# A change to a kernel

A Trainium2 kernel in raw Bass. Each change is traced through the code before it is run; then its result is given, and at the end why.

## The inputs

From the reference program:

~~~python
kernel_name = 'mk_rec_standalone_d1_rec_r8_9eeb9f'
~~~

The reference program's inputs, by name, type and shape:

~~~text
r_dx: float32 [512, 13]
r_sx: int32 [512, 26]
L0_rec_emb_table: float32 [26, 12500, 64]
L0_rec_att_w_W: float32 [64, 64]
L0_rec_att_w_b: float32 [64]
L0_rec_att_d_W: float32 [64, 1]
L0_rec_att_d_b: float32 [1]
L0_rec_bn_gamma: float32 [77]
L0_rec_bn_beta: float32 [77]
L0_rec_w1: float32 [77, 256]
L0_rec_b1: float32 [256]
L0_rec_w2: float32 [256, 128]
L0_rec_b2: float32 [128]
L0_rec_w3: float32 [128, 64]
L0_rec_b3: float32 [64]
L0_rec_wf: float32 [64, 1]
L0_rec_bf: float32 [1]
~~~

## The kernel

This version passes the check below. Parts that the changes do not touch are left out, as marked.

~~~python
import concourse.bass as bass
from concourse import mybir
from contextlib import ExitStack
F32 = mybir.dt.float32
I32 = mybir.dt.int32
ALU = mybir.AluOpType
ACT = mybir.ActivationFunctionType
AX = mybir.AxisListType
B, F, V, D, A, ND = 512, 26, 12500, 64, 64, 13
# ... lines 10 to 35 stand in the diff
        def sb(name, shape, dt=F32):
            return ctx.enter_context(nc.sbuf_tensor(name, shape, dt))
        def ps(name, shape):
            return ctx.enter_context(nc.psum_tensor(name, shape, F32))
        def sem(name):
            return ctx.enter_context(nc.semaphore(name))
        ident = sb("ident", [128, 128])
        att_w2 = sb("att_w2", [128, A])
        att_bias = sb("att_bias", [128, 1])
        att_d_slide = sb("att_d_slide", [128, 2 * (K - 1) + Q])
        score_bias = sb("score_bias", [128, 1])
        w1_sb = sb("w1_sb", [FEA, H1])
        w2_sb = sb("w2_sb", [128, H1 // 128, H2])
        w3_sb = sb("w3_sb", [H2, H3])
        wf_sb = sb("wf_sb", [H3, 1])
        b1_sb = sb("b1_sb", [128, H1 // 128])
        b2_sb = sb("b2_sb", [H2, 1])
        b3_sb = sb("b3_sb", [H3, 1])
        bf_sb = sb("bf_sb", [1, 1])
# ... lines 55 to 69 stand in the diff
        neg_max = sb("neg_max", [128, 2])
        expd = sb("expd", [128, NPAIR])
# ... lines 72 to 82 stand in the diff
        h1 = sb("h1", [128, H1 // 128, B])
        h2 = sb("h2", [H2, B])
        h3 = sb("h3", [H3, B])
        prob = sb("prob", [1, B])
        z_ps = ps("z_ps", [128, 4, 512])
        s_ps = ps("s_ps", [128, 512])
        g_ps = ps("g_ps", [128, 512])
        tr_ps = [ps(f"tr_ps{i}", [128, 512]) for i in range(2)]
        l2_ps, l3_ps = (g_ps, tr_ps[0]), (tr_ps[1], s_ps)
        sx_loaded = sem("sx_loaded")
        consts_made = sem("consts_made")
        zeros_made = sem("zeros_made")
        att_loaded = sem("att_loaded")
        dense_loaded = sem("dense_loaded")
# ... lines 97 to 103 stand in the diff
        z_ready = sem("z_ready")
        hid_ready = sem("hid_ready")
        scored = sem("scored")
        max_step = sem("max_step")
        exp_done = sem("exp_done")
        inv_done = sem("inv_done")
        skew_done = sem("skew_done")
# ... lines 111 to 117 stand in the diff
        dx_turned = sem("dx_turned")
        dx_ready = sem("dx_ready")
        feat_ready = sem("feat_ready")
        stats_done = sem("stats_done")
# ... lines 122 to 124 left out
        feat_n_ready = [sem(f"feat_n_ready{h}") for h in range(H)]
        l1_done = [sem(f"l1_done{h}") for h in range(H)]
        h1_ready = [[sem(f"h1_ready{h}{m}") for m in range(H1 // 128)] for h in range(H)]
        l2_done = [sem(f"l2_done{h}") for h in range(H)]
        h2_ready = [sem(f"h2_ready{h}") for h in range(H)]
        l3_done = [sem(f"l3_done{h}") for h in range(H)]
        h3_ready = [sem(f"h3_ready{h}") for h in range(H)]
# ... lines 132 to 168 stand in the diff
                sp.dma_start(att_bias[p:p + D, :], att_wb.rearrange("(a n) -> a n", n=1)).then_inc(att_loaded, 16)
            sp.wait_ge(zeros_made, 1)
            for h in range(H):
                p = h * D
                sp.dma_start(att_d_slide[p:p + D, 2 * (K - 1) + h:2 * (K - 1) + h + 1],
                             att_d).then_inc(att_loaded, 16)
            sp.dma_start(score_bias[:, :], att_db.partition_broadcast(128)).then_inc(att_loaded, 16)
            sp.dma_start(w1_sb[:, :], w1).then_inc(dense_loaded, 16)
            sp.dma_start(w2_sb[:, :, :], w2.rearrange("(m p) n -> p m n", p=128)).then_inc(dense_loaded, 16)
            sp.dma_start(w3_sb[:, :], w3).then_inc(dense_loaded, 16)
            sp.dma_start(wf_sb[:, :], wf).then_inc(dense_loaded, 16)
            for m in range(H1 // 128):
                sp.dma_start(b1_sb[:, m:m + 1],
                             b1[m * 128:(m + 1) * 128].rearrange("(p n) -> p n", n=1)).then_inc(dense_loaded, 16)
            sp.dma_start(b2_sb[:, :], b2.rearrange("(p n) -> p n", n=1)).then_inc(dense_loaded, 16)
            sp.dma_start(b3_sb[:, :], b3.rearrange("(p n) -> p n", n=1)).then_inc(dense_loaded, 16)
            sp.dma_start(bf_sb[:, :], bf.rearrange("(p n) -> p n", n=1)).then_inc(dense_loaded, 16)
# ... lines 186 to 236 stand in the diff
                    pe.wait_ge(prod_ready, (u + 1) * 2)
                if n >= 2:
                    pe.wait_ge(hid_ready, n - 1)
                cols = prod[:, u % PROD_RING, :, :].rearrange("p (k c) n -> p k (c n)", k=2)
                for h in range(H):
                    rows = slice(h * D, (h + 1) * D)
                    for kk in range(2):
# ... lines 244 to 277 stand in the diff
                        m = 4 * (n // 2 - lo) + 2 * h + n % 2
                        mm = nc.tensor.matmul(g_bank(q)[D * h:D * (h + 1), j * C * F:(j + 1) * C * F],
                                              emb[:, n, h, :],
# ... lines 281 to 328 stand in the diff
                for m in range(H1 // 128):
                    nc.tensor.matmul(z_ps[:, 2 * h + m, 0:BH], w1_sb[:, m * 128:(m + 1) * 128],
                                     feat_n[:, h * BH:(h + 1) * BH], start=True, stop=True).then_inc(l1_done[h], 1)
            for h in range(H):
                for m in range(H1 // 128):
                    pe.wait_ge(h1_ready[h][m], 1)
                    mm = nc.tensor.matmul(l2_ps[h][:, 0:BH], w2_sb[:, m, :], h1[:, m, h * BH:(h + 1) * BH],
                                          start=(m == 0), stop=(m == H1 // 128 - 1))
                mm.then_inc(l2_done[h], 1)
            for h in range(H):
                pe.wait_ge(h2_ready[h], 1)
                nc.tensor.matmul(l3_ps[h][0:H3, 0:BH], w3_sb[:, :], h2[:, h * BH:(h + 1) * BH],
                                 start=True, stop=True).then_inc(l3_done[h], 1)
            for h in range(H):
                pe.wait_ge(h3_ready[h], 1)
                nc.tensor.matmul(z_ps[0:1, h, 0:BH], wf_sb[:, :], h3[:, h * BH:(h + 1) * BH],
                                 start=True, stop=True).then_inc(logit_done[h], 1)
        @block.scalar
        def _(act):
            def spread(v):
# ... lines 349 to 356 stand in the diff
                    act.wait_ge(scored, u - (HID_RING - 1))
                act.wait_ge(z_ready, n + 1)
                nc.scalar.activation(hid[:, u % HID_RING, :, lo:lo + width],
                                     z_ps[:, 2 * (n % 2):2 * (n % 2) + 2, 0:width], ACT.Relu,
                                     bias=att_bias[:, :], scale=1.0).then_inc(hid_ready, 1)
            def exponentials(b):
                act.wait_ge(max_step, (b + 1) * 2)
                if b > 0:
# ... lines 365 to 390 stand in the diff
            def relu_bias(dst, src, bias, ready):
                nc.scalar.activation(dst, src, ACT.Relu, bias=bias, scale=1.0).then_inc(ready, 1)
            for h in range(H):
                act.wait_ge(l1_done[h], 1)
                relu_bias(h1[:, 0, h * BH:(h + 1) * BH], z_ps[:, 2 * h, 0:BH], b1_sb[:, 0:1], h1_ready[h][0])
            act.wait_ge(l2_done[1], 1)
            relu_bias(h2[:, BH:B], l2_ps[1][:, 0:BH], b2_sb[:, :], h2_ready[1])
            act.wait_ge(l3_done[1], 1)
# ... lines 399 to 431 stand in the diff
                left = bass.AP(t.tensor, t.offset, [list(t.ap)[0], [Q, X], [0, NDELTA], [1, F]])
                e = emb_t[:, v, :, :]
                right = bass.AP(e.tensor, e.offset + 1, [list(e.ap)[0], [FW, X], [1, NDELTA], [1, F]])
                slot = prod[:, v % PROD_RING, :, :]
                nc.vector.tensor_tensor(slot[:, :, 0:NFULL].rearrange("p x (s i) -> p x s i", i=F), left, right,
                                        ALU.mult).then_inc(prod_ready, 1)
                nc.vector.tensor_tensor(slot[:, :, NFULL:NPAIR],
                                        t[:, 0:X * Q].rearrange("p (x j) -> p x j", j=Q)[:, :, 0:F // 2],
                                        e[:, :, F // 2:F], ALU.mult).then_inc(prod_ready, 1)
            def maxima(b):
                dve.wait_ge(scored, BLOCKS[b][1])
                nc.vector.tensor_reduce(neg_max[:, 0:1], s_ps[:, 0:NPAIR], AX.X, ALU.max, negate=True).then_inc(max_step, 1)
                dve.wait_ge(max_step, b * 2 + 1)
                nc.vector.scalar_tensor_tensor(out=neg_max[:, 1:2], in0=neg_max[:, 0:1], scalar=score_bias[:, :],
                                               in1=score_bias[:, :], op0=ALU.subtract, op1=ALU.add).then_inc(max_step, 1)
            def weights(b):
                dve.wait_ge(exp_done, b + 1)
                nc.vector.reciprocal(denom[:, 1:2], denom[:, 0:1]).then_inc(inv_done, 1)
                dve.wait_ge(inv_done, b + 1)
                if b > 0:
                    dve.wait_ge(compact_ready, b)
                base = att_skew[:, :, :]
                part = list(base.ap)[0]
                full = bass.AP(base.tensor, base.offset + 1, [part, [1, NDELTA], [FW + 1, F]])
                half = bass.AP(base.tensor, base.offset + F // 2, [part, [FW + 1, F // 2]])
                nc.vector.tensor_scalar(full, expd[:, 0:NFULL].rearrange("p (s i) -> p s i", i=F),
# ... lines 458 to 467 stand in the diff
            def pooling(q):
# ... lines 469 to 486 stand in the diff
                dve.wait_ge(feat_ready, (t + 1) * H)
                for h in range(H):
# ... lines 489 to 526 stand in the diff
            nc.vector.reciprocal(bn_tmp[:, 1:2], bn_tmp[:, 0:1]).then_inc(bn_step, 1)
            dve.wait_ge(bn_step, 2)
            nc.vector.tensor_tensor(bn_tmp[:, 2:3], bn_tmp[:, 1:2], gamma_sb[:, :], ALU.mult).then_inc(bn_step, 1)
            nc.vector.tensor_scalar(bn_tmp[:, 3:4], bn_mv[:, 0:1], -1.0, None, ALU.mult).then_inc(neg_mean, 1)
            dve.wait_ge(neg_mean, 1)
            dve.wait_ge(bn_step, 3)
            nc.vector.scalar_tensor_tensor(out=bn_tmp[:, 4:5], in0=bn_tmp[:, 2:3], scalar=bn_tmp[:, 3:4],
                                           in1=beta_sb[:, :], op0=ALU.mult, op1=ALU.add).then_inc(bn_step, 1)
            dve.wait_ge(bn_step, 4)
            for h in range(H):
                nc.vector.tensor_scalar(feat_n[:, h * BH:(h + 1) * BH], feat[:, h * BH:(h + 1) * BH], bn_tmp[:, 2:3],
                                        bn_tmp[:, 4:5], ALU.mult, ALU.add).then_inc(feat_n_ready[h], 1)
            def relu_bias(dst, src, bias, ready):
                nc.vector.tensor_scalar(dst, src, bias, 0.0, ALU.add, ALU.max).then_inc(ready, 1)
            for h in range(H):
                dve.wait_ge(l1_done[h], 2)
                relu_bias(h1[:, 1, h * BH:(h + 1) * BH], z_ps[:, 2 * h + 1, 0:BH], b1_sb[:, 1:2], h1_ready[h][1])
            dve.wait_ge(l2_done[0], 1)
            relu_bias(h2[:, 0:BH], l2_ps[0][:, 0:BH], b2_sb[:, :], h2_ready[0])
            dve.wait_ge(l3_done[0], 1)
            relu_bias(h3[:, 0:BH], l3_ps[0][0:H3, 0:BH], b3_sb[:, :], h3_ready[0])
# ... lines 548 to 550 left out
def kernel(**inputs):
# ... lines 552 to 556 left out
    for name in _INS:
        a = np.ascontiguousarray(inputs[name])
        arrays[f"in_{name}"] = a
        args.append(nc.dram_tensor(f"in_{name}", a.shape, mybir.dt.from_np(a.dtype), kind="ExternalInput").ap())
    args.append(nc.dram_tensor("out_prob", (B,), F32, kind="ExternalOutput").ap())
# ... lines 562 to 564 left out
~~~

## The check

Each version is built for the chip and then run in the instruction-level simulator with its race detector on. The run must end, and the outputs must be finite and agree with the reference within bounds. A version can fail by a data race, a semaphore race, a deadlock, NaN or inf, wrong values, a read of memory that it has not written, or a refusal by the build. The simulator fills memory that was never written with NaN and refuses most reads of bytes that still belong to an earlier tile.

## Change 1, to the kernel above

~~~diff
--- before.py
+++ after.py
@@ -10,26 +10,43 @@
 H1, H2, H3 = 256, 128, 64
 FEA = D + ND
 EPS = 1e-5
-H, C, K, T = 2, 4, 16, 4
+H, C, K = 2, 4, 16
 BH = B // H
 Q = 32
 NDELTA = F // 2 - 1
 NFULL = NDELTA * F
 NPAIR = F * (F - 1) // 2
 FW = F + NDELTA
-NU = T * K // 2
+NS = 2
+KM = 26
+SPARE = Q - F
+EXTRA = KM * SPARE // F
+UM, UE = KM // 2, EXTRA // 2
+NU = NS * (UM + UE)
 X = 2 * C
 CS = NPAIR + 1
 UC = C * CS
 ROUNDS = ((0, 436), (436, 436), (872, 432))
 NR = len(ROUNDS)
 PROD_RING, HID_RING = 3, 2
-BLOCKS = ((0, 8), (8, 16), (16, 24), (24, 28), (28, 32))
+NG = NS * H * KM
+N_EXTRA = NS * H * C * EXTRA
+EXTRA_AT = (7, 13, 19, 25, 29, 31)
+MAIN_AT = tuple(v for v in range(NU) if v not in EXTRA_AT)
+NEEDS = tuple(s * UM + ((x + 1) * 2 * F - 1) // (2 * SPARE) for s in range(NS) for x in range(UE))
+BLOCKS = ((0, 6), (6, 12), (12, 18), (18, 24), (24, 28), (28, 32))
 LAST = len(BLOCKS) - 1
+NPOS = NU // 2
 NQ = NU // 2
-BATCH = 2 * 2 * C
-FIRST_ROWS = 32
-assert T * K * H * C == B and C * Q == 128 and H * D == 128 and NFULL + F // 2 == NPAIR
+BATCH = 2 * X
+GROUP_A = 224
+assert NU * X * H == B and C * Q == 128 and H * D == 128 and NFULL + F // 2 == NPAIR
+assert EXTRA * F == KM * SPARE and N_EXTRA + NG * C == B
+def column(v):
+    if v in EXTRA_AT:
+        n = EXTRA_AT.index(v)
+        return X * n if n < 4 else GROUP_A + 16 + X * (n - 4)
+    return 4 * X + X * MAIN_AT.index(v)
 def afm_kernel(nc, dx, sx, table, att_w, att_wb, att_d, att_db, gamma, beta,
                w1, b1, w2, b2, w3, b3, wf, bf, out):
     with ExitStack() as ctx:
@@ -55,15 +72,18 @@
         gamma_sb = sb("gamma_sb", [FEA, 1])
         beta_sb = sb("beta_sb", [FEA, 1])
         eps_sb = sb("eps_sb", [FEA, 1])
-        dx_rows = sb("dx_rows", [128, T, FEA])
-        sx_raw = sb("sx_raw", [128, C, F], I32)
-        field_base = sb("field_base", [128, F], I32)
-        sx_wrap = sb("sx_wrap", [128, C, F])
-        sx_pos = sb("sx_pos", [128, C, F])
-        sx_clip = sb("sx_clip", [128, C, F])
-        rows_f = sb("rows_f", [128, C, Q])
-        rows_all = sb("rows_all", [128, 128], I32)
-        emb = sb("emb", [128, T * K, H, D])
+        dx_rows = sb("dx_rows", [128, 2 * H, FEA])
+        sx_raw = sb("sx_raw", [NG, C, Q], I32)
+        field_flat = sb("field_flat", [1, EXTRA, F], I32)
+        field_base = sb("field_base", [128, Q], I32)
+        sx_wrap = sb("sx_wrap", [NG, C, Q])
+        sx_pos = sb("sx_pos", [NG, C, Q])
+        sx_clip = sb("sx_clip", [NG, C, Q])
+        rows_f = sb("rows_f", [NG, C, Q])
+        rows_all = sb("rows_all", [128, NG], I32)
+        emb = sb("emb", [128, 2 * NU, H, D])
+        extra_t = sb("extra_t", [128, NS, C, KM * SPARE])
+        extra_stage = sb("extra_stage", [128, 2, C, Q])
         emb_t = sb("emb_t", [128, NU, X, FW])
         prod = sb("prod", [128, PROD_RING, X, CS])
         hid = sb("hid", [128, HID_RING, H, UC])
@@ -72,11 +92,12 @@
         denom = sb("denom", [128, 2])
         att_skew = sb("att_skew", [128, F, FW])
         att_compact = sb("att_compact", [128, Q, F])
+        att_last = sb("att_last", [128, F, Q])
         att_diag = sb("att_diag", [128, 2, Q, C, F])
-        pooled_i = sb("pooled_i", [128, 2, BATCH, F])
+        pooled_i = sb("pooled_i", [128, 2 * BATCH, F])
         pooled = sb("pooled", [128, BH])
         feat = sb("feat", [FEA, B])
-        bn_raw = sb("bn_raw", [FEA, T * H, 6])
+        bn_raw = sb("bn_raw", [FEA, 2 * H, 6])
         bn_mv = sb("bn_mv", [FEA, 2])
         bn_tmp = sb("bn_tmp", [FEA, 5])
         feat_n = sb("feat_n", [FEA, B])
@@ -97,7 +118,13 @@
         rows_step = sem("rows_step")
         rows_turned = sem("rows_turned")
         rows_ready = sem("rows_ready")
-        gathered = [sem(f"gathered{u}") for u in range(NU)]
+        base_made = sem("base_made")
+        base_loaded = sem("base_loaded")
+        gathered = [sem(f"gathered{m}") for m in range(NS * UM)]
+        extra_ready = sem("extra_ready")
+        staged = sem("staged")
+        unturned = sem("unturned")
+        rows_back = sem("rows_back")
         turned = sem("turned")
         emb_t_ready = sem("emb_t_ready")
         prod_ready = sem("prod_ready")
@@ -111,7 +138,6 @@
         fold_done = sem("fold_done")
         diag_ready = sem("diag_ready")
         compact_ready = sem("compact_ready")
-        spread_ready = sem("spread_ready")
         g_ready = sem("g_ready")
         g_used = sem("g_used")
         pooled_done = sem("pooled_done")
@@ -132,37 +158,47 @@
         logit_done = [sem(f"logit_done{h}") for h in range(H)]
         prob_ready = sem("prob_ready")
         stored = sem("stored")
-        WARM_GATHER, WARM_SOFTMAX, WARM_NORM = 12, 16, 18
-        N_ATT, N_DENSE = 16 * 7, 16 * 13
-        DX_AT = 2
-        TURN_AT = {1: (0, 1), 2: (1, 1), 30: (29, 1), 31: (30, 1)}
-        for v in range(3, 30):
-            TURN_AT[v] = (v - 1, 0)
-        def turns_at(u, place):
-            return [v for v in range(1, NU) if TURN_AT[v] == (u, place)]
-        def block_of(u):
-            return next(b for b, (lo, hi) in enumerate(BLOCKS) if lo <= u < hi)
-        def block_ended(u):
-            return next((b for b, (_, hi) in enumerate(BLOCKS) if hi == u), None)
-        POOL_AT = {}
-        for b in range(LAST):
-            lo, hi = BLOCKS[b]
-            for i, q in enumerate(range(lo // 2, hi // 2)):
-                POOL_AT.setdefault(hi + 4 + i if b < LAST - 1 else NU, []).append(q)
-        LAST_Q = BLOCKS[LAST][0] // 2
-        OWN_Q = BLOCKS[LAST - 1][0] // 2
-        G_BANK = {OWN_Q: tr_ps[0][:, :], OWN_Q + 1: tr_ps[1][:, :], LAST_Q: z_ps[:, 0, :], LAST_Q + 1: z_ps[:, 1, :]}
-        WARM_BANK = z_ps[:, 3, :]
+        WARM_GATHER, WARM_SOFTMAX, WARM_NORM = 12, 12, 18
+        N_ATT, N_DENSE = 16 * 7, 16 * (11 + 6 * H)
+        TURN_AT = {1: (0, "T"), 2: (0, "P"), 3: (0, "E"), 4: (1, "P"), 5: (1, "E"), 6: (2, "P"), 7: (2, "E")}
+        for v in range(8, NU):
+            TURN_AT[v] = (v // 2 - 1, "P" if v in EXTRA_AT else "T")
+        TURN_AT[NU - 1] = (NPOS - 2, "E")
+        UNTURN_AT = {v: (v // 2 - 1, "T") for v in EXTRA_AT}
+        UNTURN_AT[EXTRA_AT[0]], UNTURN_AT[NU - 1] = (2, "P"), (NPOS - 2, "P")
+        STAGE_AT = {v: (v // 2 - 2, "E") for v in EXTRA_AT}
+        STAGE_AT[NU - 1] = (NPOS - 2, "T")
+        DX_PAIR = 2
+        POOL_AT = {(6, "P"): [0], (7, "P"): [1], (8, "P"): [2], (9, "P"): [3], (10, "P"): [4], (11, "P"): [5],
+                   (12, "P"): [6], (13, "T"): [7], (13, "P"): [8], (14, "P"): [9], (15, "T"): [10], (15, "P"): [11]}
+        OWN_Q, LAST_Q = BLOCKS[LAST - 1][0] // 2, BLOCKS[LAST][0] // 2
+        G_BANK = {10: tr_ps[0][:, :], 12: tr_ps[1][:, :], 13: g_ps[:, :]}
+        WARM_BANK = tr_ps[0][:, :]
+        def at(table, p, place):
+            return [v for v in sorted(table) if table[v] == (p, place)]
+        def block_of(v):
+            return next(b for b, (lo, hi) in enumerate(BLOCKS) if lo <= v < hi)
+        def block_ended(p):
+            return next((b for b, (_, hi) in enumerate(BLOCKS) if hi == 2 * p), None)
         def g_bank(q):
             return G_BANK.get(q, g_ps[:, :])
-        def diag_piece(copy, b, c, half, ready):
-            part = 2 * (BLOCKS[b][1] - BLOCKS[b][0])
-            quad, m = slice(Q * c, Q * (c + 1)), slice(half * part, (half + 1) * part)
-            copy(att_diag[quad, b % 2, m, c, :], att_compact[quad, m, :]).then_inc(ready, 1)
+        def diag_piece(copy, b, c, ready):
+            quad, m = slice(Q * c, Q * c + F), 4 * (BLOCKS[b][1] - BLOCKS[b][0])
+            copy(att_diag[quad, b % 2, 0:m, c, :], att_compact[quad, 0:m, :]).then_inc(ready, 16)
+        def extra_sx(i):
+            rows = sx[i * C * EXTRA:(i + 1) * C * EXTRA, :].rearrange("(c e) f -> c (e f)", c=C)
+            return rows.rearrange("c (k q) -> k c q", q=SPARE)
         block = ctx.enter_context(nc.Block())
         @block.sync
         def _(sp):
-            sp.dma_start(sx_raw[:, :, :], sx.rearrange("(g c) f -> g c f", c=C)).then_inc(sx_loaded, 16)
+            sp.dma_start(sx_raw[:, :, 0:F], sx[N_EXTRA:B, :].rearrange("(g c) f -> g c f", c=C)).then_inc(sx_loaded, 16)
+            for i in range(2):
+                sp.dma_start(sx_raw[i * KM:(i + 1) * KM, :, F:Q], extra_sx(i)).then_inc(sx_loaded, 16)
+            sp.wait_ge(base_made, 1)
+            for i in range(NS * H):
+                sp.dma_start(field_base[i * KM:(i + 1) * KM, F:Q],
+                             field_flat[:, :, :].rearrange("a e f -> a (e f)").rearrange("a (k q) -> a k q", q=SPARE)
+                             ).then_inc(base_loaded, 16)
             for h in range(H):
                 p = h * D
                 sp.dma_start(att_w2[p:p + D, :], att_w).then_inc(att_loaded, 16)
@@ -186,51 +222,77 @@
             sp.dma_start(gamma_sb[:, :], gamma.rearrange("(p n) -> p n", n=1)).then_inc(dense_loaded, 16)
             sp.dma_start(beta_sb[:, :], beta.rearrange("(p n) -> p n", n=1)).then_inc(dense_loaded, 16)
             sp.wait_ge(zeros_made, 2)
-            for hh in range(2):
-                sp.dma_start(dx_rows[:, 2 * hh:2 * hh + 2, D:FEA],
-                             dx.rearrange("(t p) n -> p t n", p=128)[:, 2 * hh:2 * hh + 2, :]).then_inc(dense_loaded, 16)
-            for b in range(LAST):
+            for h in range(H):
+                for i, lo, hi in ((0, 0, 24), (1, 24, 32), (1, 240, 256)):
+                    first = 0 if lo != 240 else 2
+                    rows = dx[(i * H + h) * C * EXTRA:(i * H + h + 1) * C * EXTRA, :].rearrange("(c e) n -> e c n", c=C)
+                    sp.dma_start(dx_rows[lo % 128:lo % 128 + hi - lo, 2 * h + lo // 128, D:FEA],
+                                 rows[first:first + (hi - lo) // C, :, :]).then_inc(dense_loaded, 16)
+                for i, lo, hi in ((0, 32, 128), (0, 128, 136), (1, 136, 240)):
+                    row = N_EXTRA + (i * H + h) * KM * C + lo - (32, 136)[i]
+                    sp.dma_start(dx_rows[lo % 128:lo % 128 + hi - lo, 2 * h + lo // 128, D:FEA],
+                                 dx[row:row + hi - lo, :]).then_inc(dense_loaded, 16)
+            for b in range(LAST - 1):
                 sp.wait_ge(compact_ready, b + 1)
                 if b == 0:
-                    sp.wait_ge(zeros_made, 5)
+                    sp.wait_ge(zeros_made, 6)
                 elif b > 1:
                     sp.wait_ge(g_ready, BLOCKS[b - 1][0] // 2)
-                used = 4 * (BLOCKS[b][1] - BLOCKS[b][0])
                 for c in range(C):
-                    quad = slice(Q * c, Q * (c + 1))
-                    sp.dma_start(att_diag[quad, b % 2, 0:used, c, :], att_compact[quad, 0:used, :]).then_inc(diag_ready, 16)
+                    diag_piece(sp.dma_start, b, c, diag_ready)
             sp.wait_ge(prob_ready, H)
-            sp.dma_start(out.rearrange("(a n) -> a n", a=1), prob[:, :]).then_inc(stored, 16)
-            sp.wait_ge(stored, 16)
+            p2 = prob[:, :].rearrange("a (h n) -> a h n", h=H)
+            main = out[N_EXTRA:B].rearrange("(a s h n) -> a s h n", a=1, s=NS, h=H)
+            for i, lo in ((0, 32), (1, 136)):
+                sp.dma_start(main[:, i], p2[:, :, lo:lo + KM * C]).then_inc(stored, 16)
+            extra = out[0:N_EXTRA].rearrange("(a s h c e) -> a s h e c", a=1, s=NS, h=H, c=C)
+            for h in range(H):
+                for i, first, lo, hi in ((0, 0, 0, 24), (1, 0, 24, 32), (1, 2, 240, 256)):
+                    sp.dma_start(extra[:, i, h, first:first + (hi - lo) // C, :],
+                                 p2[:, h, lo:hi].rearrange("a (e c) -> a e c", c=C),
+                                 allow_slow_non_contiguous=True).then_inc(stored, 16)
+            sp.wait_ge(stored, 16 * (NS + 3 * H))
         @block.gpsimd
         def _(pool):
-            nc.gpsimd.iota(field_base[:, :], pattern=[[V, F]], base=0, channel_multiplier=0).then_inc(consts_made, 1)
+            nc.gpsimd.iota(field_flat[:, :, :], pattern=[[0, EXTRA], [V, F]], base=0, channel_multiplier=0).then_inc(base_made, 1)
+            nc.gpsimd.iota(field_base[:, 0:F], pattern=[[V, F]], base=0, channel_multiplier=0).then_inc(consts_made, 1)
             nc.gpsimd.memset(ident[:, :], 0.0).then_inc(consts_made, 1)
             nc.gpsimd.memset(eps_sb[:, :], EPS).then_inc(consts_made, 1)
             pool.wait_ge(consts_made, 3)
             nc.gpsimd.affine_select(out=ident[:, :], in_=ident[:, :], compare_op=ALU.not_equal, fill=1.0,
                                     base=0, pattern=[[-1, 128]], channel_multiplier=1).then_inc(consts_made, 1)
-            for n in range(T * K):
-                for h in range(H):
-                    g = n * H + h
-                    if g == 0:
-                        pool.wait_ge(rows_ready, 1)
-                    elif g == FIRST_ROWS:
-                        pool.wait_ge(rows_ready, 2)
-                    nc.gpsimd.indirect_dma_start(
-                        emb[:, n, h, :], None, table.rearrange("f v d -> (f v) d"),
-                        bass.IndirectOffsetOnAxis(ap=rows_all[:, g:g + 1], axis=0),
-                    ).then_inc(gathered[n // 2], 16)
+            for m, v in enumerate(MAIN_AT):
+                for kk in range(2):
+                    for h in range(H):
+                        g = (m // UM * H + h) * KM + 2 * (m % UM) + kk
+                        if (m, kk, h) == (0, 0, 0):
+                            pool.wait_ge(rows_ready, 1)
+                        elif (m, kk, h) == (UM, 0, 0):
+                            pool.wait_ge(rows_ready, 2)
+                        nc.gpsimd.indirect_dma_start(
+                            emb[:, 2 * v + kk, h, :], None, table.rearrange("f v d -> (f v) d"),
+                            bass.IndirectOffsetOnAxis(ap=rows_all[:, g:g + 1], axis=0),
+                        ).then_inc(gathered[m], 16)
         @block.tensor
         def _(pe):
             def turn(v):
-                pe.wait_ge(gathered[v], 2 * H * 16)
+                if v in EXTRA_AT:
+                    pe.wait_ge(rows_back, EXTRA_AT.index(v) + 1)
+                else:
+                    pe.wait_ge(gathered[MAIN_AT.index(v)], 2 * H * 16)
                 if v >= 2:
                     pe.wait_ge(prod_ready, (v - 1) * 2)
                 for kk in range(2):
                     last = nc.tensor.transpose(tr_ps[v % 2][:, kk * 128:(kk + 1) * 128],
                                                emb[:, 2 * v + kk, :, :].rearrange("p h d -> p (h d)"), ident[:, :])
                 last.then_inc(turned, 1)
+            def unturn(v):
+                pe.wait_ge(staged, EXTRA_AT.index(v) + 1)
+                pe.wait_ge(prod_ready, (v - 1) * 2)
+                for kk in range(2):
+                    last = nc.tensor.transpose(tr_ps[v % 2][:, kk * 128:(kk + 1) * 128],
+                                               extra_stage[:, kk, :, :].rearrange("p c j -> p (c j)"), ident[:, :])
+                last.then_inc(unturned, 1)
             def hidden(u, r):
                 n, (lo, width) = u * NR + r, ROUNDS[r]
                 if r == 0:
@@ -244,34 +306,32 @@
                         mm = nc.tensor.matmul(z_ps[kk * A:(kk + 1) * A, 2 * (n % 2) + h, 0:width], att_w2[rows, :],
                                               cols[rows, kk, lo:lo + width], start=True, stop=True)
                 mm.then_inc(z_ready, 1)
-            def scores(u, h):
+            def scores(u):
                 b = block_of(u)
                 lo, hi = BLOCKS[b]
-                if h == 0:
-                    pe.wait_ge(hid_ready, (u + 1) * NR)
-                    if u == lo and b > 0:
-                        pe.wait_ge(exp_done, b)
-                w = 2 * (u - lo) + h
-                for c in range(C):
-                    mm = nc.tensor.matmul(s_ps[Q * c:Q * (c + 1), 0:NPAIR],
-                                          att_d_slide[:, 2 * (K - 1 - w):2 * (K - 1 - w) + Q],
-                                          hid[:, u % HID_RING, h, c * CS:c * CS + NPAIR],
-                                          start=(u == lo and h == 0), stop=(u == hi - 1 and h == 1))
-                if h == 1:
-                    mm.then_inc(scored, 1)
+                pe.wait_ge(hid_ready, (u + 1) * NR)
+                if u == lo and b > 0:
+                    pe.wait_ge(exp_done, b)
+                for h in range(H):
+                    w = 2 * (u - lo) + h
+                    for c in range(C):
+                        mm = nc.tensor.matmul(s_ps[Q * c:Q * (c + 1), 0:NPAIR],
+                                              att_d_slide[:, 2 * (K - 1 - w):2 * (K - 1 - w) + Q],
+                                              hid[:, u % HID_RING, h, c * CS:c * CS + NPAIR],
+                                              start=(u == lo and h == 0), stop=(u == hi - 1 and h == 1))
+                mm.then_inc(scored, 1)
             def pool_batch(q):
                 b = block_of(2 * q)
                 lo = BLOCKS[b][0]
-                if b == LAST:
-                    pe.wait_ge(spread_ready, 2 * C)
-                else:
-                    pe.wait_ge(diag_ready, (b + 1) * 16 * C)
+                pe.wait_ge(diag_ready, (b + 1) * 16 * C)
                 if q == 0:
                     pe.wait_ge(dx_ready, 1)
-                elif q < OWN_Q:
-                    pe.wait_ge(g_used, q)
-                elif q < LAST_Q:
+                elif q == 10:
+                    pe.wait_ge(prod_ready, (NU - 1) * 2)
+                elif q == 12:
                     pe.wait_ge(prod_ready, NU * 2)
+                else:
+                    pe.wait_ge(g_used, {11: 10, 13: 12}.get(q, q))
                 for j in range(4):
                     n = 4 * q + j
                     for h in range(H):
@@ -281,48 +341,64 @@
                                               att_diag[:, b % 2, m, :, :].rearrange("p c i -> p (c i)"),
                                               start=True, stop=True)
                 mm.then_inc(g_ready, 1)
+            def pool_last():
+                lo, hi = BLOCKS[LAST]
+                pe.wait_ge(compact_ready, LAST + 1)
+                for n in range(2 * lo, 2 * hi):
+                    for h in range(H):
+                        m = 4 * (n // 2 - lo) + 2 * h + n % 2
+                        for c in range(C):
+                            j = (n - 2 * lo) * F
+                            mm = nc.tensor.matmul(z_ps[D * h:D * (h + 1), c, j:j + F], emb[Q * c:Q * c + F, n, h, :],
+                                                  att_last[Q * c:Q * c + F, :, m], start=True, stop=True)
+                mm.then_inc(g_ready, 1)
             def turn_dx():
                 pe.wait_ge(dense_loaded, N_DENSE)
-                for t in range(T):
+                for t in range(2 * H):
                     mm = nc.tensor.transpose(g_ps[0:FEA, t * 128:(t + 1) * 128], dx_rows[:, t, :], ident[:, :])
                 mm.then_inc(dx_turned, 1)
             def keep_warm(n, bank):
                 for _ in range(n):
                     nc.tensor.matmul(bank[:, 0:128], ident[:, :], ident[:, :], start=True, stop=True)
+            def at_place(p, place):
+                for v in at(TURN_AT, p, place):
+                    if UNTURN_AT.get(v) == (p, place):
+                        unturn(v)
+                    turn(v)
+                for v in at(UNTURN_AT, p, place):
+                    if TURN_AT[v] != (p, place):
+                        unturn(v)
+                for q in POOL_AT.get((p, place), ()):
+                    pool_batch(q)
             pe.wait_ge(consts_made, 4)
-            pe.wait_ge(rows_step, 5)
-            nc.tensor.transpose(tr_ps[1][:, 0:128], rows_f[:, :, :].rearrange("p c j -> p (c j)"),
-                                ident[:, :]).then_inc(rows_turned, 1)
+            pe.wait_ge(rows_step, 4)
+            nc.tensor.transpose(tr_ps[1][:, 0:NG], rows_f[:, :, :].rearrange("p c j -> p (c j)"),
+                                ident[0:NG, 0:NG]).then_inc(rows_turned, 1)
             keep_warm(WARM_GATHER, z_ps[:, 0, :])
             pe.wait_ge(rows_ready, 2)
             turn(0)
             pe.wait_ge(att_loaded, N_ATT)
-            for u in range(NU):
-                late = u > 0 and block_ended(u) is None and u - 1 in [lo for lo, _ in BLOCKS]
-                for v in turns_at(u, 0):
-                    turn(v)
+            for p in range(NPOS):
+                u = 2 * p
                 hidden(u, 0)
-                for v in turns_at(u, 1):
-                    turn(v)
-                if u > 0 and not late:
-                    scores(u - 1, 0)
                 hidden(u, 1)
                 if u > 0:
-                    scores(u - 1, 0 if late else 1)
+                    scores(u - 1)
+                at_place(p, "T")
                 hidden(u, 2)
-                if late:
-                    scores(u - 1, 1)
-                if u == DX_AT:
+                hidden(u + 1, 0)
+                at_place(p, "P")
+                if p == DX_PAIR:
                     turn_dx()
-                for q in POOL_AT.get(u, ()):
-                    pool_batch(q)
-            scores(NU - 1, 0)
-            scores(NU - 1, 1)
-            for q in POOL_AT[NU]:
+                hidden(u + 1, 1)
+                hidden(u + 1, 2)
+                scores(u)
+                at_place(p, "E")
+            scores(NU - 1)
+            for q in range(OWN_Q, LAST_Q):
                 pool_batch(q)
             keep_warm(WARM_SOFTMAX, WARM_BANK)
-            for q in range(LAST_Q, NQ):
-                pool_batch(q)
+            pool_last()
             keep_warm(WARM_NORM, WARM_BANK)
             for h in range(H):
                 pe.wait_ge(feat_n_ready[h], 1)
@@ -349,8 +425,25 @@
                 act.wait_ge(turned, v + 1)
                 src = tr_ps[v % 2][:, 0:X * Q].rearrange("p (x j) -> p x j", j=Q)
                 dst = emb_t[:, v, :, :]
-                nc.scalar.copy(dst[:, :, 0:Q], src).then_inc(emb_t_ready, 1)
-                nc.scalar.copy(dst[:, :, Q:FW], src[:, :, Q - F:FW - F]).then_inc(emb_t_ready, 1)
+                nc.scalar.copy(dst[:, :, 0:F], src[:, :, 0:F]).then_inc(emb_t_ready, 1)
+                nc.scalar.copy(dst[:, :, F:FW], src[:, :, 0:FW - F]).then_inc(emb_t_ready, 1)
+            def spread_extra(v):
+                s, k = divmod(2 * MAIN_AT.index(v), KM)
+                src = tr_ps[v % 2][:, 0:X * Q].rearrange("p (k c j) -> p k c j", c=C, j=Q)[:, :, :, F:Q]
+                dst = extra_t[:, s, :, k * SPARE:(k + 2) * SPARE].rearrange("p c (k q) -> p k c q", q=SPARE)
+                nc.scalar.copy(dst, src).then_inc(extra_ready, 1)
+            def stage(v):
+                n = EXTRA_AT.index(v)
+                act.wait_ge(extra_ready, NEEDS[n] + 1)
+                if n > 0:
+                    act.wait_ge(unturned, n)
+                s, x = divmod(n, UE)
+                src = extra_t[:, s, :, 2 * x * F:2 * (x + 1) * F].rearrange("p c (k j) -> p k c j", j=F)
+                nc.scalar.copy(extra_stage[:, :, :, 0:F], src).then_inc(staged, 1)
+            def rows_again(v):
+                act.wait_ge(unturned, EXTRA_AT.index(v) + 1)
+                nc.scalar.copy(emb[:, 2 * v:2 * v + 2, :, :].rearrange("p k h d -> p (k h d)"),
+                               tr_ps[v % 2][:, 0:2 * 128]).then_inc(rows_back, 1)
             def relu(u, r):
                 n, (lo, width) = u * NR + r, ROUNDS[r]
                 if r == 0 and u >= HID_RING:
@@ -365,26 +458,39 @@
                     act.wait_ge(skew_done, b * 2)
                 nc.scalar.activation(expd[:, :], s_ps[:, 0:NPAIR], ACT.Exp, bias=neg_max[:, 1:2], scale=1.0,
                                      accum_out=denom[:, 0:1]).then_inc(exp_done, 1)
+            def at_place(p, place):
+                for v in at(TURN_AT, p, place):
+                    spread(v)
+                    if v not in EXTRA_AT:
+                        spread_extra(v)
+                for v in at(UNTURN_AT, p, place):
+                    rows_again(v)
+                for v in at(STAGE_AT, p, place):
+                    stage(v)
+            for i in range(2, NS * H):
+                act.dma_start(sx_raw[i * KM:(i + 1) * KM, :, F:Q], extra_sx(i)).then_inc(sx_loaded, 16)
             nc.scalar.preload_act_table(ACT.Exp)
+            act.wait_ge(zeros_made, 5)
             spread(0)
+            spread_extra(0)
             act.wait_ge(att_loaded, N_ATT)
-            for u in range(NU):
-                ended = block_ended(u - 1)
-                for v in turns_at(u, 0):
-                    spread(v)
+            for p in range(NPOS):
+                u = 2 * p
                 relu(u, 0)
-                for v in turns_at(u, 1):
-                    spread(v)
-                if ended is not None:
-                    exponentials(ended)
                 relu(u, 1)
+                at_place(p, "T")
+                if block_ended(p) is not None:
+                    exponentials(block_ended(p))
                 relu(u, 2)
+                relu(u + 1, 0)
+                at_place(p, "P")
+                relu(u + 1, 1)
+                relu(u + 1, 2)
+                at_place(p, "E")
+            act.wait_ge(compact_ready, LAST)
+            for c in range(C // 2):
+                diag_piece(nc.scalar.copy, LAST - 1, c, diag_ready)
             exponentials(LAST)
-            act.wait_ge(compact_ready, LAST + 1)
-            act.wait_ge(g_ready, OWN_Q)
-            for c in range(C // 2):
-                for half in range(2):
-                    diag_piece(nc.scalar.copy, LAST, c, half, spread_ready)
             act.wait_ge(bn_step, 1)
             nc.scalar.activation(bn_tmp[:, 0:1], bn_mv[:, 1:2], ACT.Sqrt, bias=eps_sb[:, :], scale=1.0).then_inc(std_done, 1)
             nc.scalar.preload_act_table(ACT.Sigmoid)
@@ -399,33 +505,34 @@
             relu_bias(h3[:, BH:B], l3_ps[1][0:H3, 0:BH], b3_sb[:, :], h3_ready[1])
             for h in range(H):
                 act.wait_ge(logit_done[h], 1)
-                nc.scalar.activation(prob[:, :].rearrange("a (n h c) -> a h n c", h=H, c=C)[:, h],
-                                     z_ps[0:1, h, 0:BH].rearrange("a (n c) -> a n c", c=C), ACT.Sigmoid,
+                nc.scalar.activation(prob[:, h * BH:(h + 1) * BH], z_ps[0:1, h, 0:BH], ACT.Sigmoid,
                                      bias=bf_sb[:, :], scale=1.0).then_inc(prob_ready, 1)
         @block.vector
         def _(dve):
             for tile in (att_d_slide[:, :], dx_rows[:, :, 0:D], att_skew[:, :, :]):
                 nc.vector.memset(tile, 0.0).then_inc(zeros_made, 1)
-            dve.wait_ge(sx_loaded, 16)
-            dve.wait_ge(consts_made, 1)
+            dve.wait_ge(sx_loaded, 16 * (1 + NS * H))
             nc.vector.tensor_scalar(sx_wrap[:, :, :], sx_raw[:, :, :], 0.0, float(V), ALU.is_lt, ALU.mult).then_inc(rows_step, 1)
             dve.wait_ge(rows_step, 1)
             nc.vector.tensor_tensor(sx_pos[:, :, :], sx_raw[:, :, :], sx_wrap[:, :, :], ALU.add).then_inc(rows_step, 1)
             dve.wait_ge(rows_step, 2)
             nc.vector.tensor_scalar(sx_clip[:, :, :], sx_pos[:, :, :], 0.0, float(V - 1), ALU.max, ALU.min).then_inc(rows_step, 1)
             dve.wait_ge(rows_step, 3)
-            base = field_base[:, :].rearrange("p (a f) -> p a f", a=1)
-            nc.vector.tensor_tensor(rows_f[:, :, 0:F], sx_clip[:, :, :], base.broadcast_to([128, C, F]),
+            dve.wait_ge(consts_made, 1)
+            dve.wait_ge(base_loaded, 16 * NS * H)
+            base = field_base[0:NG, :].rearrange("p (a j) -> p a j", a=1)
+            nc.vector.tensor_tensor(rows_f[:, :, :], sx_clip[:, :, :], base.broadcast_to([NG, C, Q]),
                                     ALU.add).then_inc(rows_step, 1)
-            nc.vector.tensor_tensor(rows_f[:, :, F:Q], sx_clip[:, :, 0:Q - F],
-                                    base[:, :, 0:Q - F].broadcast_to([128, C, Q - F]), ALU.add).then_inc(rows_step, 1)
             dve.wait_ge(rows_turned, 1)
-            nc.vector.tensor_copy(rows_all[:, 0:FIRST_ROWS], tr_ps[1][:, 0:FIRST_ROWS]).then_inc(rows_ready, 1)
-            nc.vector.tensor_copy(rows_all[:, FIRST_ROWS:128], tr_ps[1][:, FIRST_ROWS:128]).then_inc(rows_ready, 1)
+            nc.vector.tensor_copy(rows_all[:, 0:H * KM], tr_ps[1][:, 0:H * KM]).then_inc(rows_ready, 1)
+            nc.vector.tensor_copy(rows_all[:, H * KM:NG], tr_ps[1][:, H * KM:NG]).then_inc(rows_ready, 1)
             nc.vector.memset(prod[:, :, :, NPAIR:CS], 0.0).then_inc(zeros_made, 1)
+            nc.vector.memset(extra_stage[:, :, :, F:Q], 0.0).then_inc(zeros_made, 1)
             nc.vector.memset(att_diag[:, :, :, :, :], 0.0).then_inc(zeros_made, 1)
             def products(v):
                 dve.wait_ge(emb_t_ready, (v + 1) * 2)
+                if v not in EXTRA_AT:
+                    dve.wait_ge(extra_ready, MAIN_AT.index(v) + 1)
                 if v >= PROD_RING:
                     dve.wait_ge(z_ready, (v - PROD_RING + 1) * NR)
                 t = tr_ps[v % 2][:, :]
@@ -458,10 +565,13 @@
                                         denom[:, 1:2], None, ALU.mult).then_inc(skew_done, 1)
                 nc.vector.tensor_scalar(half, expd[:, NFULL:NPAIR], denom[:, 1:2], None, ALU.mult).then_inc(skew_done, 1)
                 dve.wait_ge(skew_done, (b + 1) * 2)
-                lo = Q - NDELTA
-                nc.vector.tensor_copy(att_skew[:, lo:F, Q - F:FW - F], att_skew[:, lo:F, Q:FW]).then_inc(fold_done, 1)
+                lo = F - NDELTA
+                nc.vector.tensor_copy(att_skew[:, lo:F, 0:FW - F], att_skew[:, lo:F, F:FW]).then_inc(fold_done, 1)
             def compact(b):
                 dve.wait_ge(fold_done, b + 1)
+                if b == LAST:
+                    nc.vector.transpose(att_last[:, :, :], att_skew[:, :, 0:Q]).then_inc(compact_ready, 1)
+                    return
                 if b > 0:
                     dve.wait_ge(diag_ready, b * 16 * C)
                 nc.vector.transpose(att_compact[:, :, :].rearrange("p m i -> p i m"), att_skew[:, :, 0:Q]).then_inc(compact_ready, 1)
@@ -469,18 +579,33 @@
                 dve.wait_ge(g_ready, q + 1)
                 if q >= 2:
                     dve.wait_ge(pooled_done, q - 1)
+                half = pooled_i[:, q % 2 * BATCH:(q % 2 + 1) * BATCH, :]
                 e = emb_t[:, 2 * q:2 * q + 2, :, 0:F].rearrange("p u x j -> p (u x) j")
-                nc.vector.tensor_tensor(pooled_i[:, q % 2, :, :],
-                                        g_bank(q)[:, 0:BATCH * F].rearrange("p (x i) -> p x i", i=F), e,
+                nc.vector.tensor_tensor(half, g_bank(q)[:, 0:BATCH * F].rearrange("p (x i) -> p x i", i=F), e,
                                         ALU.mult).then_inc(g_used, 1)
                 dve.wait_ge(g_used, q + 1)
-                nc.vector.tensor_reduce(pooled[:, q * BATCH:(q + 1) * BATCH], pooled_i[:, q % 2, :, :],
+                first, step = column(2 * q), column(2 * q + 1) - column(2 * q)
+                base = pooled[:, first:first + 1]
+                dst = bass.AP(base.tensor, base.offset, [list(base.ap)[0], [step, 2], [1, X]])
+                nc.vector.tensor_reduce(dst, half.rearrange("p (u x) i -> p u x i", x=X), AX.X, ALU.add).then_inc(pooled_done, 1)
+            def pooling_last():
+                lo, hi = BLOCKS[LAST]
+                dve.wait_ge(g_ready, LAST_Q + 1)
+                dve.wait_ge(pooled_done, LAST_Q)
+                nk = 2 * (hi - lo)
+                e = emb_t[:, lo:hi, :, 0:F].rearrange("p u (k c) j -> p (u k) c j", c=C)
+                g = z_ps[:, :, 0:nk * F].rearrange("p c (n i) -> p n c i", i=F)
+                nc.vector.tensor_tensor(pooled_i[:, :, :].rearrange("p (n c) i -> p n c i", c=C), g, e, ALU.mult).then_inc(g_used, 1)
+                dve.wait_ge(g_used, LAST_Q + 1)
+                base = pooled[:, GROUP_A:GROUP_A + 1]
+                dst = bass.AP(base.tensor, base.offset, [list(base.ap)[0], [X, 2], [2 * X, 2], [1, X]])
+                nc.vector.tensor_reduce(dst, pooled_i[:, :, :].rearrange("p (t w x) i -> p t w x i", t=2, x=X),
                                         AX.X, ALU.add).then_inc(pooled_done, 1)
             feat_h = feat[:, :].rearrange("p (h n) -> p h n", h=H)
-            GROUP = BH // T
+            GROUPS = ((0, GROUP_A), (GROUP_A, BH))
             def statistics(t):
-                dve.wait_ge(pooled_done, (t + 1) * NQ // T)
-                cols = slice(t * GROUP, (t + 1) * GROUP)
+                dve.wait_ge(pooled_done, LAST_Q + t)
+                cols = slice(*GROUPS[t])
                 for h in range(H):
                     nc.vector.tensor_copy(feat_h[0:D, h, cols], pooled[h * D:(h + 1) * D, cols]).then_inc(feat_ready, 1)
                 dve.wait_ge(dx_ready, 1)
@@ -489,38 +614,37 @@
                     nc.vector.bn_stats(bn_raw[:, t * H + h, :], feat_h[:, h, cols]).then_inc(stats_done, 1)
             dve.wait_ge(zeros_made, 4)
             products(0)
-            for u in range(NU):
-                for q in POOL_AT.get(u - 1, ()):
+            for p in range(NPOS):
+                for q in POOL_AT.get((p - 1, "P"), ()):
+                    if q != 9:
+                        pooling(q)
+                if block_ended(p) is not None:
+                    maxima(block_ended(p))
+                if block_ended(p - 1) is not None:
+                    weights(block_ended(p - 1))
+                    compact(block_ended(p - 1))
+                for q in POOL_AT.get((p, "T"), ()):
                     pooling(q)
-                    if q % (NQ // T) == NQ // T - 1:
-                        statistics(q // (NQ // T))
-                if u + 1 < NU:
-                    products(u + 1)
-                if u == DX_AT:
+                for v in [v for v in range(1, NU) if TURN_AT[v][0] == p]:
+                    if v == NU - 1:
+                        pooling(9)
+                    products(v)
+                if p == DX_PAIR:
                     dve.wait_ge(dx_turned, 1)
-                    nc.vector.tensor_copy(feat[D:FEA, :].rearrange("p (h n c) -> p h n c", h=H, c=C),
-                                          g_ps[D:FEA, :].rearrange("p (n h c) -> p h n c", h=H, c=C)).then_inc(dx_ready, 1)
-                if block_ended(u) is not None:
-                    maxima(block_ended(u))
-                if block_ended(u - 1) is not None:
-                    weights(block_ended(u - 1))
-                    compact(block_ended(u - 1))
-            for q in POOL_AT[NU - 1] + POOL_AT[NU]:
-                pooling(q)
-                if q % (NQ // T) == NQ // T - 1:
-                    statistics(q // (NQ // T))
+                    nc.vector.tensor_copy(feat[D:FEA, :], g_ps[D:FEA, :]).then_inc(dx_ready, 1)
+            for c in range(C // 2, C):
+                dve.wait_ge(compact_ready, LAST)
+                diag_piece(nc.vector.tensor_copy, LAST - 1, c, diag_ready)
+            pooling(11)
             maxima(LAST)
+            pooling(OWN_Q)
             weights(LAST)
             compact(LAST)
-            dve.wait_ge(compact_ready, LAST + 1)
-            dve.wait_ge(g_ready, OWN_Q)
-            for c in range(C // 2, C):
-                for half in range(2):
-                    diag_piece(nc.vector.tensor_copy, LAST, c, half, spread_ready)
-            for q in range(LAST_Q, NQ):
-                pooling(q)
-            statistics(T - 1)
-            dve.wait_ge(stats_done, T * H)
+            pooling(OWN_Q + 1)
+            statistics(0)
+            pooling_last()
+            statistics(1)
+            dve.wait_ge(stats_done, 2 * H)
             nc.vector.bn_aggr(bn_mv[:, :], bn_raw[:, :, :].rearrange("p t s -> p (t s)")).then_inc(bn_step, 1)
             dve.wait_ge(std_done, 1)
             dve.wait_ge(dense_loaded, N_DENSE)
~~~

### Trace

1. Hunks, in order.
- Constants: NS, KM, SPARE, EXTRA, MAIN_AT, EXTRA_AT, NEEDS, six BLOCKS, `column`.
- Tensors: 104-row index buffers, `field_flat`, `extra_t`, `extra_stage`, `att_last`, flattened `pooled_i`.
- Semaphores: `base_made`, `base_loaded`, `extra_ready`, `staged`, `unturned`, `rows_back`; `spread_ready` goes.
- Schedule tables: place T/P/E, G_BANK, `diag_piece` with increment 16.
- SP: index, dx and output DMAs permuted. Pool: second iota, new gather loop.
- PE: `unturn`, `pool_last`, paired loop. ACT: `spread_extra`, `stage`, `rows_again`.
- DVE: index arithmetic, fold, `pooling_last`, two statistics groups, new order.

2. Constants. EXTRA=26*6//26=6, UM=13, UE=3, NU=32, NG=104, N_EXTRA=96, and 96+104*4=512. NEEDS is 4, 8, 12, 17, 21, 25. Both asserts hold.

3. Index loading. `sx_loaded` gets 1+2 DMAs from SP and 2 from ACT, and DVE waits `16 * (1 + NS * H)`=80. `base_loaded` gets 4 and the wait is 64. Columns 0:26 of `field_base` come from an iota that is the first `consts_made` increment, and 26:32 from `field_flat` after `base_made`. All 32 columns of `rows_f` are thus written, and `rows_step` reaches the 4 that PE wants. The DMA from `field_flat` has shape [1,26,6] against [26,6]; counts agree at 156, and whether the builder compares ranks is not shown. The dx loads ([6,4,13] into [24,13]) have the same question.

4. Does a spare lane carry the right field? `extra_sx` gives lane (k,c,q) flat element 6k+q of six rows of 26, and `field_flat` is flattened the same way. `spread_extra` stores at k*6, and `stage` cuts at 2x*26. Row e=2x+k results, so the values match.

5. Is `extra_t` complete when `stage` reads it? n=0: needs main 4, v=4, spread at (1,"P"); stage(7) is at (1,"E"). Middle, n=2: main 12 is v=14 at (6,"T"); stage(19) at (7,"E"). Last, n=5: main 25 is v=30 at (14,"T"), before stage(31) within that place. Each also waits `extra_ready`. `extra_stage` columns 26:32 are zeroed before ACT passes `zeros_made` 5; reuse waits `unturned`.

6. tr_ps reuse. unturn(7) at (2,"P") waits `prod_ready` 12, so products(5) has read bank 1; products also waited `extra_ready`, so ACT's second read is finished. turn(7) at (2,"E") waits `rows_back`. For v=31: unturn at (14,"P") waits 60, products through 29; rows_again precedes turn at (14,"E"). No overlap between PE and a reader remains.

7. Can the loop block? hidden(2p) and hidden(2p+1) need turns 2p and 2p+1: p=0 has turn(1) at T before hidden(1,0); p=2 has 4 and 5 from p=1; p=15 has 30 and 31 from p=14. turn(2p+3) at T waits products(2p+1), which wants `z_ready` only through hidden(2p-2). At p=14, scores(28) waits `exp_done` 5; ACT's exponentials(4) needs maxima(4), which needs scored 28, issued by PE earlier in p=14. DVE then does products(30), pooling(9), products(31); PE issues pool_batch(9) at (14,"P"), before turn(31). The chain advances.

8. att_diag slots. SP at b=2 waits `g_ready` 3 and at b=3 waits 6, releasing blocks 0 and 1. Block 4 is written by ACT and DVE with no `g_ready` wait: could it overwrite block 2's slot under pool batches 6 to 8? compact(4) stands at DVE p=15, after pooling(9) passed `g_ready` 10, and both writers wait `compact_ready` 5. That orders it.

9. `diag_ready` mixes DMA and compute increments. compact(4) waits 256, all sixteen DMAs, before any compute piece can run; four pieces of 16 give 320, the wait for q=12. Lower thresholds are met only by their own block's DMAs, because compact(b) waits b*64. An intermediate ambiguity does not arise. The Trainium skill's front page gives compute semaphores an increment of 1 and DMA 16; it does not say that a compute increment of 16 is refused, so some build risk stays.

10. Fold. lo=14; row 14 spills at column 26, row 25 fills 26..37. Copying 26:38 onto 0:12 meets no own column of rows 14..25, which start at 15. Spare columns 26..31 are junk, but `diag_piece` copies 26 partitions and the other diagonal rows stay zero from the memset, against finite emb.

11. Pool banks. q=10 takes tr_ps[0] after `prod_ready` 62 (products 30); q=12 takes tr_ps[1] after 64. q=11 reuses g_ps after g_used 10 (pooling 9), q=13 after 12 (pooling 11). WARM_BANK is tr_ps[0]: pool_batch(13)'s wait already covers pooling(10). After the loop, DVE does pieces, pooling(11), maxima(5), pooling(12); ACT does its pieces before exponentials(5). q=12's 320 is reachable, with no cycle.

12. `pool_last`. Operands start at 32c with 26 rows, and output goes to bank c. The Trainium skill's TensorE page allows starts 0/32/64/96, and its PSUM page forbids different row tiles sharing a bank at once; here each row tile has its own bank. z_ps is free, as scores(31) waited every relu. `compact_ready` 6 covers `att_last`. m=4*(u-lo)+2h+kk agrees with the column that scores fill.

13. `pooling_last`. n=8, c=4, i=26 from four banks; one PSUM input, one SBUF. The reduce input has four free dims, the output three. Targets: v=28→224, 29→240, 30→232, 31→248; `column` gives the same. Earlier q may have a negative step (q=3: 80 to 0, -80); the addresses stay inside `pooled`, and the Trainium skill reports a backward step on VectorE reads, without covering this write.

14. Statistics. Groups 0:224 and 224:256 wait 14 and 15; `pooled_done` ends at 15. The widths differ, so bn_aggr must weigh by count; six values per record are consistent with that, though no printed line shows it.

15. dx and output. dx_rows receives e 0..5 at 0:24, e 0..1 at 24:32, e 2..5 at 240:256, main at 32:136 and 136:240, the order of `column`. N_DENSE=16*(11+12) matches the DMAs. Stores: 2+6, wait 128; the slices cover out once.

16. Space: the named large tensors add to about 195 KB of the roughly 213 KB usable, well clear.

17. No fault was reached. The riskiest new access is the ACT/DVE write into att_diag for block 4, closed by `dve.wait_ge(g_ready, q + 1)` in pooling(9) before compact(4). Remaining doubts are build rules and unequal-group aggregation. The forecast is a pass.

Verdict before the run: it passes the check (chance of passing: 77 in 100).

### Result

The version passed the check. It also gave the right result on a Trainium2 chip.

## Why change 1 passed

A near version failed with a data race:

~~~text
PsumBankConflict: PSUM bank conflict (core 0): DVE READ(tr_ps0) and the earlier Activation READ(tr_ps0) both use PSUM bank 6, partitions 0-31, and nothing orders them: the earlier instruction is Activation instruction #5 and engine DVE is only synchronized with Activation instructions through #4.
Prior Instruction I-1692 : ACT TensorCopy out=[dt.float32@extra_t_set:[[1248, 128], [6, 2], [156, 4], [1, 6]]] in=[dt.float32@tr_ps0_set+26:[[512, 128], [32, 8], [1, 6]]]  update:S[extra_ready]++1
[cut]
~~~

From that version to this one:

~~~diff
--- before.py
+++ after.py
@@ -532,4 +532,6 @@
             def products(v):
                 dve.wait_ge(emb_t_ready, (v + 1) * 2)
+                if v not in EXTRA_AT:
+                    dve.wait_ge(extra_ready, MAIN_AT.index(v) + 1)
                 if v >= PROD_RING:
                     dve.wait_ge(z_ready, (v - PROD_RING + 1) * NR)
~~~

The tightest place is the third ACT read of each main unit's bank. `spread(v)` makes two copies that raise `emb_t_ready`; `spread_extra(v)` then reads columns `F:Q` of the same `tr_ps[v % 2]` and raises only `extra_ready`. On DVE, `products(v)` reads that bank as `left`. Its `dve.wait_ge(emb_t_ready, (v + 1) * 2)` covers the two copies only. `dve.wait_ge(extra_ready, MAIN_AT.index(v) + 1)` covers the third; extra units have no third copy, hence the `if`.

The near version lacks exactly those two lines. Its message names the ACT copy I-1692 from `tr_ps0_set+26` into `extra_t_set` with no offset, which is `spread_extra(0)`, and says DVE is synchronized only through ACT #4 while the copy is #5. The DVE reader is likely `products(0)`; the message cuts that off.

The rule comes from the message and from the Trainium skill's PSUM page: two engines on one bank and quadrant conflict when nothing orders them, reads against reads included and disjoint columns too. The page measured this on trn2, so the near version would likely be harmed on a chip (not run).

The trace in hindsight. The forecast was right. `NEEDS`, 80, 320 and 128 recount as written.

Step 6 came nearest, with "products also waited extra_ready, so ACT's second read is finished", but used it only for PE's reuse of the bank. ACT reading against DVE reading was not tested, and step 17 ranked the `att_diag` write as riskiest instead, so the decisive pair was closed only by implication.

The run settles the doubts of step 3 on shape ranks, step 9 on a compute increment of 16, step 13 on the negative step, and step 14 on unequal groups, each as used here and with a right result on a chip. No step rested on left-out lines; the aggregation marked in step 14 is behaviour of `bn_aggr`, whose call is printed.

To carry over. When a change adds another engine's read of a PSUM bank that signals its own semaphore, check that every other engine reading or writing that bank afterwards waits on that semaphore or on a later signal that covers it, as PE does here through `prod_ready`, since two reads at disjoint columns still conflict.
